# A change to a kernel

A Trainium2 kernel in raw Bass for eight cores. Each change is traced through the code before it is run; then its result is given, and at the end why.

## The inputs

From the reference program:

~~~python
kernel_name = 'mk_seq_postln_d1_jaxref_1024_54949a'
def setup_inputs(seed: int = 0):
    np.random.seed(seed)
    _w = jnp.asarray
    def _L0_attn_setup():
        import jax, jax.numpy as jnp
        import numpy as np
        DT = 1.0
        N_HEAD = 16
        key = jax.random.key(seed)
        ks = jax.random.split(key, 10)
        B, T, D = (2, 2048, 1024)
        s = 1.0 / np.sqrt(D)
        return {'x': jax.random.normal(ks[0], (B, T, D), dtype=jnp.float32), 'Wq': jax.random.uniform(ks[1], (D, D), jnp.float32, -s, s), 'bq': jnp.zeros((D,), jnp.float32), 'Wk': jax.random.uniform(ks[2], (D, D), jnp.float32, -s, s), 'bk': jnp.zeros((D,), jnp.float32), 'Wv': jax.random.uniform(ks[3], (D, D), jnp.float32, -s, s), 'bv': jnp.zeros((D,), jnp.float32), 'Wo': jax.random.uniform(ks[4], (D, D), jnp.float32, -s, s), 'bo': jnp.zeros((D,), jnp.float32), 'alpha': jnp.float32(0.01)}
    _L0_attn_in = _L0_attn_setup()
    def _L0_ffn_setup():
        import jax, jax.numpy as jnp
        import numpy as np
        BLOCK = 16
        _GRID = jnp.array([0.0, 0.5, 1.0, 1.5, 2.0, 3.0, 4.0, 6.0], dtype=jnp.float32)
        _MID = jnp.array([0.25, 0.75, 1.25, 1.75, 2.5, 3.5, 5.0], dtype=jnp.float32)
        def fp4_quant_dequant(x):
            shape = x.shape
            xb = x.reshape(shape[:-1] + (shape[-1] // BLOCK, BLOCK))
            scale = jnp.max(jnp.abs(xb), axis=-1, keepdims=True) / 6.0
            scale = jnp.maximum(scale, jnp.float32(1e-12))
            xn = xb / scale
            idx = jnp.searchsorted(_MID, jnp.abs(xn))
            q = _GRID[idx] * jnp.sign(xn) * scale
            return q.reshape(shape)
        def fp4_linear(x, w):
            xq = fp4_quant_dequant(x)
            wq = fp4_quant_dequant(w)
            return jnp.einsum('bsk,nk->bsn', xq, wq)
        key = jax.random.key(seed)
        k1, k2, k3, k4 = jax.random.split(key, 4)
        H, I = (1024, 2816)
        x = jax.random.normal(k1, (4, 4096, H), dtype=jnp.float32)
        w_gate = jax.random.normal(k2, (I, H), dtype=jnp.float32) * 0.02
        w_up = jax.random.normal(k3, (I, H), dtype=jnp.float32) * 0.02
        w_down = jax.random.normal(k4, (H, I), dtype=jnp.float32) * 0.02
        return {'x': x, 'w_gate': w_gate, 'w_up': w_up, 'w_down': w_down}
    _L0_ffn_in = _L0_ffn_setup()
    _d = {
        "L0_attn_x": _L0_attn_in["x"],
        "L0_attn_Wq": _L0_attn_in["Wq"],
        "L0_attn_bq": _L0_attn_in["bq"],
        "L0_attn_Wk": _L0_attn_in["Wk"],
        "L0_attn_bk": _L0_attn_in["bk"],
        "L0_attn_Wv": _L0_attn_in["Wv"],
        "L0_attn_bv": _L0_attn_in["bv"],
        "L0_attn_Wo": _L0_attn_in["Wo"],
        "L0_attn_bo": _L0_attn_in["bo"],
        "L0_attn_alpha": _L0_attn_in["alpha"],
        "L0_ffn_w_gate": _L0_ffn_in["w_gate"],
        "L0_ffn_w_up": _L0_ffn_in["w_up"],
        "L0_ffn_w_down": _L0_ffn_in["w_down"],
    }
    _x0 = _d["L0_attn_x"]
    _d["L0_attn_x"] = jax.random.normal(jax.random.fold_in(jax.random.key(seed), 1), (8, 2048, 1024), dtype=_x0.dtype)
    del _x0
    return _d
~~~

## The kernel

This version passes the check below. Parts that the changes do not touch are left out, as marked.

~~~python
import numpy as np
import concourse.bass as bass
import concourse.mybir as mybir
from concourse.bass_utils import run_bass_kernel_spmd
from contextlib import ExitStack
F32 = mybir.dt.float32
BF16 = mybir.dt.bfloat16
U16 = mybir.dt.uint16
AF = mybir.ActivationFunctionType
ALU = mybir.AluOpType
AX = mybir.AxisListType
T = 2048
D = 1024
NP = 8
NTT = T // 128
NCT = D // 128
QC = 512
NQC = T // QC
I_FF = 2816
HF = I_FF // 2
NIT = I_FF // 128
EPS = 1e-5
S_MUL = 2.0 ** 63 / 6.0
S_MIN = 1e-12 * 2.0 ** 63
X_MUL = (1.0 - 2.0 ** -24) * 2.0 ** -63
Q_MUL = 2.0 ** 63
class Sem:
    def __init__(self, nc, es, name):
        self.h = es.enter_context(nc.semaphore(name))
        self.n = 0
class Tok:
    def __init__(self, sem, at, seq):
        self.sem = sem
        self.at = at
        self.seq = seq
        self.val = None
class Prog:
    ENGS = ("tensor", "vector", "scalar", "gpsimd", "sync")
    def __init__(self):
        self.ops = {e: [] for e in self.ENGS}
        self.own = {}
        self.seq = 0
    def op(self, eng, at, fn, waits=(), sem=None, k=1, signal=True):
        self.seq += 1
        if sem is None and signal:
            sem = self.own[eng]
        tok = Tok(sem, at, self.seq) if sem is not None else None
        waits = [t for t in waits if t is not None]
        for t in waits:
            assert (t.at, t.seq) < (at, self.seq), (eng, t.at, at)
        self.ops[eng].append((at, self.seq, fn, waits, sem, k, tok))
        return tok
    def finish(self):
        for eng in self.ENGS:
            self.ops[eng].sort(key=lambda o: (o[0], o[1]))
            for (_, _, _, _, sem, k, tok) in self.ops[eng]:
                if sem is not None:
                    sem.n += k
                    tok.val = sem.n
    def emit(self, eng, e):
        done = {}
        for (_, _, fn, waits, sem, k, _) in self.ops[eng]:
            need = {}
            for t in waits:
                if t.val > need.get(t.sem, (0,))[0]:
                    need[t.sem] = (t.val, t.sem.h)
            for s, (v, h) in need.items():
                if v > done.get(s, 0):
                    e.wait_ge(h, v)
                    done[s] = v
            i = fn(e)
            if sem is not None:
                i.then_inc(sem.h, k)
def build_program():
    nc = bass.Bass("TRN2", target_bir_lowering=False)
    dram = lambda n, s, dt=F32, kind="ExternalInput": nc.dram_tensor(n, s, dt, kind=kind).ap()
# ... lines 77 to 101 left out
    with es:
        for e, n in (("tensor", "sT"), ("vector", "sV"), ("scalar", "sA"), ("gpsimd", "sG")):
            p.own[e] = Sem(nc, es, n)
        sem = lambda n: Sem(nc, es, n)
        sems = lambda n, k: [Sem(nc, es, f"{n}{i}") for i in range(k)]
        BASE = 16384
        KB = 1024
        def sb(name, cols, dt, off):
            size = cols * (4 if dt == F32 else 2)
            assert off % 32 == 0 and BASE + off + size <= 229344, (name, off, size)
            return nc.alloc_sbuf_tensor_at(name, [128, cols], dt, offset=BASE + off).ap()
        O_C = 0
        O_X = 17 * KB
        O_AT = O_X + 32 * KB
        O_R1 = O_AT + 32 * KB
        O_R2 = O_R1 + 44 * KB
        O_EV = O_R2 + 48 * KB
        O_QZ = O_EV + 10 * KB
        bqs = sb("bqs", NCT, F32, O_C)
        bq8 = sb("bq8", NCT, F32, O_C + 32)
        bks = sb("bks", NCT, F32, O_C + 64)
        aneg = sb("aneg", 1, F32, O_C + 96)
        nhalf = sb("nhalf", 1, F32, O_C + 128)
        stat = sb("stat", 64, F32, O_C + 384)
        one33 = sb("one33", 128, BF16, O_C + 640)
        bo33 = sb("bo33", D, BF16, O_C + 1 * KB)
        bvb = sb("bvb", D, F32, O_C + 5 * KB)
        tab = sb("tab", 1944, F32, O_C + 9 * KB)
        xT = sb("xTs", NCT * T, BF16, O_X).rearrange("p (q c t) -> p q c t", q=NQC, t=QC)
        attnT = sb("attnT", NP * T, BF16, O_AT).rearrange("p (c t) -> p c t", t=T)
        wqk = [[sb(f"wqk{s}{w}", NCT * 128, BF16, O_R1 + (2 * s + w) * 2 * KB)
                .rearrange("p (c m) -> p c m", m=128) for w in range(2)] for s in range(2)]
        wvs = sb("wvs", NCT * 512, BF16, O_R1 + 8 * KB).rearrange("p (c m) -> p c m", m=512)
        VW = NTT * 4 * 144
        Vt = [sb("V0", VW, BF16, O_R1 + 16 * KB), sb("V1", VW, BF16, O_R2)]
        VV = [v.rearrange("p (k n d) -> p k n d", n=4, d=144) for v in Vt]
        KT = [sb("KT0", T, BF16, O_R1 + 34 * KB), sb("KT1", T, BF16, O_R2 + 18 * KB)]
        QR = [[sb(f"Q{i}{n}", QC, BF16, o + n * KB) for n in range(4)]
              for i, o in enumerate((O_R2 + 22 * KB, O_R2 + 26 * KB, O_R1 + 38 * KB))]
        PTR = 5
        PT = [sb(f"PT{i}", 2 * QC, BF16, O_R2 + (30 + 2 * i) * KB) for i in range(PTR)]
        SD = [sb(f"SD{i}", 2 * QC, F32, O_R2 + (40 + 4 * i) * KB) for i in range(2)]
        AVs = [[sb(f"AV{h}{i}", QC, F32, O_EV + (4 * i + 2 * h) * KB) for h in range(2)]
               for i in range(2)]
        recD = sb("recD", QC, F32, O_EV + 8 * KB)
        cD = sb("cD", 8, F32, O_C + 192)
        cR = sb("cR", 8, F32, O_C + 224)
        wst = [sb(f"wst{i}", HF, F32, O_QZ + 5632 * i) for i in range(2)]
        wqo = [sb(f"wqo{i}", HF, BF16, O_QZ + 11264 + 2816 * i) for i in range(2)]
        wtr = [sb(f"wtr{i}", HF, BF16, O_QZ + 16896 + 2816 * i) for i in range(2)]
        qr = sb("qr", 88, F32, O_QZ + 22528)
        qs = sb("qs", 88, F32, O_QZ + 22880)
        ring = [sb(f"ring{i}", D, F32, O_X + 4 * KB * i) for i in range(4)]
        wo = sb("wos", NCT * D, BF16, O_X + 16 * KB).rearrange("p (c d) -> p c d", d=D)
        wdT = sb("wdT", NIT * D, BF16, O_X + 20 * KB).rearrange(
            "p (q i d) -> p q i d", i=NIT, d=128)
        wgT = sb("wgT", NIT * D, BF16, O_R1).rearrange("p (n c i) -> p n c i", c=NCT, i=128)
        wuT = sb("wuT", NIT * D, BF16, O_R1 + 44 * KB).rearrange(
            "p (n c i) -> p n c i", c=NCT, i=128)
        O_Z = O_R1 + 88 * KB
        x1qT = [sb(f"x1qT{i}", D, BF16, O_Z + 2 * KB * i).rearrange(
            "p (c t) -> p c t", t=128) for i in range(2)]
        hb = [sb(f"hb{i}", HF, F32, O_Z + 4 * KB + 5632 * i) for i in range(3)]
        hq = [sb(f"hq{i}", HF, BF16, O_Z + 20992 + 2816 * i) for i in range(2)]
        hqT = [sb(f"hqT{i}", I_FF, BF16, O_Z + 26624 + 5632 * i).rearrange(
            "p (i t) -> p i t", t=128) for i in range(2)]
        wrow = [sb(f"wrow{i}", D, F32, O_QZ + 4 * KB * i) for i in range(5)] + ring
        W_SLOT = [5, 6, 7, 8] + [(0, 1, 2, 3, 4, 5)[k % 6] for k in range(NTT - 4)]
        assert O_QZ == O_Z + 14 * KB
        stat2 = sb("stat2", 64, F32, O_C + 3 * KB)
        sg = [sb(f"sg{i}", QC, F32, O_C + 5 * KB + 2 * KB * i) for i in range(2)]
        x1q = [sb(f"x1q{i}", D, BF16, O_C + 9 * KB + 2 * KB * i) for i in range(2)]
        junk = sb("junk", D, BF16, O_C + 13 * KB)
        fr = sb("fr", 88, F32, O_C + 15 * KB)
        fs = sb("fs", 88, F32, O_C + 15 * KB + 384)
        ps = es.enter_context(nc.psum_tensor("ps", [128, 4096], F32)).ap()
        sc_ps = [ps[:, 1024 * i:1024 * (i + 1)] for i in range(3)]
        ps_ab = [ps[:, 3072:3584], ps[:, 3584:4096]]
# ... lines 180 to 182 left out
        TE, DV, AC, PO, SP = "tensor", "vector", "scalar", "gpsimd", "sync"
        op = p.op
        def quant_chain(src, xn, o, F, r, s):
# ... lines 186 to 192 left out
            return [
                (1.22 * k, lambda e: e.tensor_reduce(
                    out=r, in_=blk(src), axis=AX.X, op=ALU.max, apply_absolute_value=True)),
                (0.22, lambda e: e.tensor_scalar(
                    out=s, in0=r, scalar1=S_MUL, scalar2=S_MIN, op0=ALU.mult, op1=ALU.max)),
                (0.56 * k, lambda e: e.reciprocal(out=r, in_=s)),
                (1.23 * k, lambda e: e.scalar_tensor_tensor(
                    out=blk(xn), in0=blk(src), scalar=X_MUL, in1=bc(r),
                    op0=ALU.mult, op1=ALU.mult)),
                (0.69 * k, lambda e: e.tensor_scalar(
                    out=u, in0=hi, scalar1=32.0, scalar2=None, op0=ALU.add)),
                (0.43 * k, lambda e: e.tensor_scalar(
                    out=u, in0=u, scalar1=0xFFC0, scalar2=None, op0=ALU.bitwise_and)),
                (1.23 * k, lambda e: e.scalar_tensor_tensor(
                    out=blk(o), in0=blk(o), scalar=Q_MUL, in1=bc(s),
                    op0=ALU.mult, op1=ALU.mult)),
            ]
        d_x = sems("dX", 4)
# ... lines 211 to 213 left out
        def load_x(c, a):
            t_x[c] = op(PO, a, lambda e: e.dma_start(
                out=xT[:, c], in_=xT_h[c].rearrange("p (c t) -> p c t", t=QC)),
                sem=d_x[c], k=16)
        def load_qk(hp, a, free):
            s = hp % 2
            for w, h in ((0, wq_h), (1, wk_h)):
                t_w[hp] = op(PO, a, lambda e, w=w, h=h: e.dma_start(
                    out=wqk[s][w], in_=h[hp].rearrange("p (c m) -> p c m", m=128)),
                    [free], sem=d_w[s], k=16)
        def load_v(g, a, free):
            t_v[g] = op(PO, a, lambda e: e.dma_start(
                out=wvs, in_=wv_h[g].rearrange("p (c m) -> p c m", m=512)),
                [free], sem=d_v, k=16)
        load_qk(0, -104, None)
        load_x(0, -103)
        load_v(0, -102, None)
        load_x(1, -101)
        load_x(2, -100)
        load_x(3, -99)
        load_qk(1, -98, None)
        d_c = sem("dC")
        for dst, src in ((bqs, bq_h), (bks, bk_h), (aneg, al_h)):
            t_c = op(SP, -100, lambda e, dst=dst, src=src: e.dma_start(out=dst, in_=src),
                     sem=d_c, k=16)
        bof = sb("bof", D, F32, O_R2 + 40 * KB)
        boh = sb("boh", D, F32, O_R2 + 44 * KB)
        d_b = sem("dB")
        t_b = op(SP, -96, lambda e: e.dma_start(out=bvb, in_=bv_h), [t_x[0]], sem=d_b, k=16)
        d_o = sem("dO")
        for r0 in (0, 32):
            t_o = op(SP, -96, lambda e, r0=r0: e.dma_start(
                out=bof[r0:r0 + 1, :], in_=bo_h), [t_x[0]], sem=d_o, k=16)
        iota = lambda c0, pat, base, cm: op(
            PO, -97, lambda e: e.iota(out=tab[:, c0[0]:c0[1]], pattern=pat, base=base,
                                      channel_multiplier=cm,
                                      allow_small_or_imprecise_dtypes=True))
        iota((0, 384), [[1, 384]], -128, -1)
        iota((384, 896), [[1, 512]], 0, 0)
        iota((896, 1408), [[-1, 512]], 511, 0)
        iota((1408, 1664), [[-1, 256]], 255, 0)
        iota((1664, 1920), [[1, 256]], 0, 0)
        iota((1920, 1932), [[128, 12]], 128, -1)
        op(PO, -97, lambda e: e.memset(nhalf, -0.5))
        t_i = iota((1932, 1944), [[128, 12]], 1, 1)
        for v in Vt:
            t_one = op(DV, -95.5, lambda e, v=v: e.memset(
                v.rearrange("p (k d) -> p k d", d=72)[:, :, 64:72], 1.0))
        op(DV, -95.5, lambda e: e.memset(one33, 1.0))
        op(DV, -95.5, lambda e: e.tensor_scalar(
            out=bq8, in0=bqs, scalar1=0.125, scalar2=None, op0=ALU.mult), [t_c])
        t1 = op(DV, -95.5, lambda e: e.tensor_scalar(
            out=aneg, in0=aneg, scalar1=-1.0, scalar2=None, op0=ALU.mult), [t_c])
        t2 = op(DV, -95.5, lambda e: e.scalar_tensor_tensor(
            out=tab, in0=tab, scalar=-1.0, in1=tab, op0=ALU.mult, op1=ALU.max), [t_i])
        t3 = op(AC, -95, lambda e: e.activation(
            out=tab, in_=tab, func=AF.Exp, scale=aneg[:, 0:1]), [t1, t2])
        t_tab = op(DV, -94, lambda e: e.tensor_scalar(
            out=tab[:, 384:1920], in0=tab[:, 384:1920], scalar1=0.125, scalar2=None,
            op0=ALU.mult), [t3])
        toep = tab[:, 0:384]
        strB = tab[:, 384:896]
        strA = tab[:, 896:1408]
        strM = tab[:, 1408:1920]
        sclB = tab[:, 1920:1932]
        sclA = tab[:, 1932:1944]
        b0 = op(DV, -94.0, lambda e: e.memset(bo33[0:64, :], 0.0))
        b1 = op(DV, -93.8, lambda e: e.tensor_copy(out=bo33[0:1, :], in_=bof[0:1, :]),
                [b0, t_o])
        b2 = op(DV, -93.7, lambda e: e.tensor_copy(out=bo33[32:33, :], in_=bof[32:33, :]),
                [b1])
        b3 = op(DV, -93.6, lambda e: e.tensor_copy(out=boh[32:33, :], in_=bo33[32:33, :]), [b2])
        t_bo = op(DV, -93.5, lambda e: e.tensor_tensor(
            out=bo33[32:33, :], in0=bof[32:33, :], in1=boh[32:33, :], op=ALU.subtract), [b3])
        units = [(hp, qc) for hp in range(NP) for qc in range(NQC)]
        NU = len(units)
        def at(u, j):
            return 16 * u + j
# ... lines 292 to 297 left out
        BUF = [(j - (j > 7)) % 2 for j in range(16)]
        durs = []
        def dv(a, dur, fn, waits):
            durs.append((a, dur))
            return op(DV, a, fn, waits)
# ... lines 303 to 308 left out
        first_jobs.append(("Q", 0, 2))
        jobs = {u: [] for u in range(NU)}
        jobs[0] = [("K", 1, 0), ("K", 1, 1)]
        jobs[1] = [("Q", 0, 3), ("K", 1, 2)]
        jobs[2] = [("Q", 1, 0), ("K", 1, 3)]
        jobs[3] = [("Q", 1, 1)]
        vj = [("V", 1, t) for t in range(NTT)]
        for u in range(NU - 2):
            if u < 16:
                jobs[u] += vj[:1]
# ... lines 319 to 328 left out
        PB, DB = 4, 5
# ... lines 330 to 339 left out
        def put_proj(job, keys, bi=PB):
# ... lines 341 to 351 left out
            for i in range(NCT):
# ... lines 353 to 362 left out
                last = i == NCT - 1
                tok = op(TE, kk, fn, ft + need if i == 0 else [], signal=last)
            ke = kk + 0.1
            if kind == "V":
                f = dv(ke, 0.69, lambda e: e.tensor_tensor(
                    out=VV[g][:, tt].rearrange("p n (h d) -> p n h d", d=72)[:, :, :, 0:64],
                    in0=pt.rearrange("p (n h d) -> p n h d", n=4, h=2),
                    in1=bvb[:, g * 512:(g + 1) * 512].rearrange("p (n h d) -> p n h d", n=4, h=2),
                    op=ALU.add), [tok, t_b])
                v_tok[(g, tt)] = f
            elif kind == "K":
                f = dv(ke, 0.75, lambda e: e.tensor_scalar(
                    out=KT[hp % 2][:, c * 512:(c + 1) * 512], in0=pt,
                    scalar1=bks[:, hp:hp + 1], scalar2=None, op0=ALU.add),
                    [tok, t_c, slot_last.get(hp - 2)])
                k_tok[(hp, c)] = f
            else:
                if bi == PB:
                    ke += 2.2
                qs_ = QR[(4 * hp + c) % 3]
                old = q_last.get(4 * hp + c - 3)
                f = op(AC, ke, lambda e: e.activation(
                    out=qs_[0], in_=pt, func=AF.Identity,
                    bias=bq8[:, hp:hp + 1], scale=0.125), [tok, t_tab, old])
                q_tok[(hp, c, 0)] = f
                for n, ok, st in ((3, True, strM), (1, c > 0, strB), (2, c < 3, strA)):
                    if ok:
                        ke += 0.05
                        f = dv(ke, 0.75, lambda e, n=n, st=st: e.scalar_tensor_tensor(
                            out=qs_[n], in0=pt, scalar=bqs[:, hp:hp + 1], in1=st,
                            op0=ALU.add, op1=ALU.mult), [f, old])
                        q_tok[(hp, c, n)] = f
            bfree[bi] = ([f], ke)
# ... lines 396 to 398 left out
            if kind == "V" and g == 0 and tt == NTT - 1:
                load_v(1, ke + 0.1, tok)
        def score(u, kt, half, n, q0, q1, out, a, need, signal):
            hp, r0 = units[u][0], 64 * half
            return op(TE, a, lambda e: e.matmul(
                out=out, lhsT=KT[hp % 2][r0:r0 + 64, kt * 128:(kt + 1) * 128],
                rhs=QR[u % 3][n][r0:r0 + 64, q0:q1], start=True, stop=True,
                tile_position=(r0, 0)), need, signal=signal)
        def put_score(u, j, nominal):
            hp, qc = units[u]
# ... lines 409 to 425 left out
            if need_d:
# ... lines 427 to 429 left out
                tok = d_a[0] = score(u, 4 * qc + b, h, 0, q0, q0 + 256,
                                     dt[:, 256 * h:256 * h + 256], k0, need_d, True)
            if st[0] == "N":
                order = (1, 0) if j % 4 == 0 else (0, 1)
                for half in order:
                    tk = score(u, st[1], half, n, 0, 512, pt[:, half * 512:half * 512 + 512],
                               k0, need if half == order[0] else [], half == order[1])
            else:
                q0 = 256 if j == 3 else 0
                for i, k in enumerate(st[1:]):
                    for half in range(2):
                        c0 = 512 * half + 256 * i
                        tk = score(u, k, half, n, q0, q0 + 256, pt[:, c0:c0 + 256], k0,
                                   need if i + half == 0 else [], i + half == 2)
            s_tok[(u, j)] = (tk, k0)
            free_at[buf] = 1e9
            if j % 4 == 1:
                n = b // 2
                old = sd_exp[n]
                km = max(k0 + 0.3, old.at + 0.02 if old is not None else -1e9)
                x0 = 128 * (1 - b % 2)
                f = dv(km, 0.69, lambda e: e.tensor_tensor(
                    out=SD[n][:, 512 * (b % 2):512 * (b % 2) + 512].rearrange(
                        "p (h q) -> p h q", h=2),
                    in0=dt.rearrange("p (h q) -> p h q", h=2),
                    in1=toep[:, x0:x0 + 256].unsqueeze(1).broadcast_to([128, 2, 256]),
                    op=ALU.mult), [tok, t_tab, old, t_bo if u == 0 else None])
                bfree[DB] = ([f], km)
                s_tok[(u, 8 * n + 7)] = (f, km)
            slot_last[hp] = tk
            q_last[u] = tk
        d_a = [None]
        pt_n = [0]
        pt_free = [None] * PTR
        evac = {}
        norm = {}
        ex_last = [-50.0]
        av_at = [-50.0]
        def put_exp(u, j):
            hp, qc = units[u]
            st = steps[u][j]
            exp_put.add((u, j))
            tok, a0 = s_tok[(u, j)]
            k0 = max(ex_last[0] + 0.02, at(u, j) + 1.0, a0 + 0.05)
            ri = pt_n[0] % PTR
            pt_n[0] += 1
            if pt_free[ri] is not None:
                k0 = max(k0, pt_free[ri].at + 0.02)
            ex_last[0] = k0
            need = [tok, pt_free[ri], t_tab]
            if st[0] == "D":
                f = op(AC, k0, lambda e: e.activation(
                    out=PT[ri], in_=SD[j // 8], func=AF.Exp), need)
                sd_exp[j // 8] = f
            else:
                src = sc_ps[BUF[j]]
                if st[0] == "N":
                    m = 4 * qc - st[1] - 1 if st[1] < 4 * qc else st[1] - 4 * qc - 4
                    scl = (sclB if st[1] < 4 * qc else sclA)[:, m:m + 1]
                    f = op(AC, k0, lambda e: e.activation(
                        out=PT[ri], in_=src, func=AF.Exp, scale=scl), need)
                else:
                    for i in range(2):
                        m = 1 - i if j == 3 else i
                        scl = (sclB if j == 3 else sclA)[:, m:m + 1]
                        part = lambda t, i=i: t.rearrange("p (h q) -> p h q", h=2)[
                            :, :, 256 * i:256 * i + 256]
                        f = op(AC, k0, lambda e, scl=scl, part=part: e.activation(
                            out=part(PT[ri]), in_=part(src), func=AF.Exp, scale=scl),
                            need if i == 0 else [], signal=i == 1)
                free_tok[BUF[j]], free_at[BUF[j]] = [f], k0
            g = hp // 4
            first, last = j == 0, j == 15
            need = [f] + [v_tok[(g, k)] for k in st[1:]] + [t_one if u == 0 and first else None]
            ka = max([k0 + (2.6 if first else 0.5), av_at[0] + 0.02]
                     + [t.at + 0.02 for t in need if t is not None])
            if first and u > 0:
                need = need + evac[u - 1]
                ka = max([ka] + [t.at + 0.02 for t in evac[u - 1]])
            if st[0] == "N":
                prods = [(h, st[1], 512 * h, 0, 512) for h in range(2)]
            else:
                q0 = 256 if j in (3, 15) else 0
                prods = [(h, k, 512 * h + 256 * i if st[0] == "F" else 256 * h + 512 * i, q0, 256)
                         for i, k in enumerate(st[1:]) for h in range(2)]
            for i, (h, k, c0, q0, w) in enumerate(prods):
                tok = op(TE, ka, lambda e, h=h, k=k, c0=c0, q0=q0, w=w: e.matmul(
                    out=ps_ab[h][:, q0:q0 + w], lhsT=VV[g][:, k, hp % 4, 8 * h:8 * h + 128],
                    rhs=PT[ri][:, c0:c0 + w], start=first, stop=j > 12,
                    skip_group_check=True), need if i == 0 else [], signal=i == len(prods) - 1)
            av_at[0] = ka
            pt_free[ri] = tok
            av_last[hp] = tok
            if last:
                put_norm(u, ka, tok)
        d_n1 = sem("dN1")
        d_n2 = sem("dN2")
        d_n3 = sem("dN3")
        d_n4 = sem("dN4")
        recip = [None]
        def put_norm(u, ka, av):
            hp, qc = units[u]
            s = u % 2
            ev = []
            for half in range(2):
                ev.append(dv(ka + 0.1 + 0.01 * half, 0.68, lambda e, half=half: e.tensor_copy(
                    out=AVs[s][half], in_=ps_ab[half]), [av, norm.get(u - 2)]))
            evac[u] = ev
            for half, row in enumerate((64, 56)):
                t1 = op(PO, ka + 0.5, lambda e, half=half, row=row: e.dma_start(
                    out=den_d[s:s + 1, half * QC:(half + 1) * QC],
                    in_=AVs[s][half][row:row + 1, :]), ev, sem=d_n1, k=16)
            t2 = op(PO, ka + 0.6, lambda e: e.dma_start(
                out=cD, in_=den_d[s].rearrange("(p j) -> p j", j=8)), [t1, recip[0]],
                sem=d_n2, k=16)
            kr = ka + 8.0 if u < NU - 1 else ka + 19.0
            t3 = dv(kr, 0.15, lambda e: e.reciprocal(out=cR, in_=cD), [t2, rec_st[0]])
            recip[0] = t3
            t4 = op(PO, kr + 0.1, lambda e: e.dma_start(
                out=rec_d[s].rearrange("(p j) -> p j", j=8), in_=cR), [t3], sem=d_n3, k=16)
            rec_st[0] = t4
            for half in range(2):
                t5 = op(PO, kr + 0.2, lambda e, half=half: e.dma_start(
                    out=recD[64 * half:64 * half + 64, :],
                    in_=rec_d[s:s + 1, half * QC:(half + 1) * QC].broadcast_to([64, QC])),
                    [t4, norm.get(u - 1)], sem=d_n4, k=16)
            km = ka + 18.0 if u < NU - 1 else ka + 33.0
            for half in range(2):
                lo = slice(64 * half, 64 * half + 64)
                norm[u] = dv(km + 0.1 * half, 0.68, lambda e, half=half, lo=lo: e.tensor_tensor(
                    out=attnT[lo, hp, qc * QC:(qc + 1) * QC], in0=AVs[s][half][lo, :],
                    in1=recD[lo, :], op=ALU.mult), [t5])
        rec_st = [None]
        for i, job in enumerate(first_jobs):
            put_proj(job, [-48.0 + 2.0 * i] * 8, bi=(4, 5, 0, 1, 2, 3)[i % 6])
        for i in range(2):
            free_tok[i] = bfree[2 * i][0] + bfree[2 * i + 1][0]
            free_at[i] = max(bfree[2 * i][1], bfree[2 * i + 1][1])
        exps = [(u, j) for u in range(NU) for j in range(16)]
        xi = 0
        def drain(cond):
            nonlocal xi
            while cond():
                put_exp(*exps[xi])
                xi += 1
        seq = []
        for u in range(NU):
            for j in range(16):
                if steps[u][j][0] != "D":
                    seq.append((at(u, j) - 0.98, "S", u, j))
            n = len(jobs[u])
            for i, job in enumerate(jobs[u]):
                b_ = at(u, 4 * (i * 4 // n) + 0.6)
                seq.append((b_, "P", job, [b_ + x for x in (0, 0, 0, 1, 1, 1, 2, 2)]))
        seq.sort(key=lambda t: t[0])
        for nominal, kind, a_, b_ in seq:
            if kind == "P":
                put_proj(a_, b_)
            else:
                drain(lambda: free_at[BUF[b_]] > 1e8
                      or a_ > 0 and b_ % 4 == 0 and (a_ - 1, 8 * (b_ // 8) + 7) not in exp_put)
                put_score(a_, b_, nominal)
        drain(lambda: xi < len(exps))
        A_END = ex_last[0] + 4.0
        t_attn = [norm[u] for u in range(NU - 4, NU)]
        wg_r = wg_h.rearrange("(n q) c -> n q c", q=128)
        wu_r = wu_h.rearrange("(n q) c -> n q c", q=128)
# ... lines 597 to 608 left out
        U_US, P_US = 1.27, 0.95
# ... lines 610 to 612 left out
        def fill_gaps(slack):
            t, i, out, ka = t_of(-18.0), 0, [], -18.0
            while i < len(durs) and durs[i][0] <= ka:
                i += 1
            for _, _, F in chunks:
                for d, _ in quant_chain(wst[0][:, 0:F], wst[0][:, 0:F], wqo[0][:, 0:F], F, qr, qs):
                    while i < len(durs) and t + d > t_of(durs[i][0]) + slack:
                        t = max(t, t_of(durs[i][0])) + durs[i][1]
                        ka = durs[i][0]
                        i += 1
                    nk = durs[i][0] if i < len(durs) else 1e9
                    ka = max(ka + 1e-5, min(k_of(t), nk - 0.005))
                    out.append((ka, k_of(t)))
                    t += d
            return out, k_of(t)
        for slack in (0.2, 0.4, 0.6, 0.8, 1.0, 1.5, 2.0, 3.0, 5.0, 8.0):
            places, q_end = fill_gaps(slack)
            if q_end < at(NU - 1, 2):
                break
        places = iter(places)
# ... lines 633 to 635 left out
        def w_load(k, a):
            src, _, F = chunks[k]
            loads[k] = op(SP, a, lambda e: e.dma_start(out=wst[k % 2][:, 0:F], in_=src),
                          [w_read.get(k - 2), t_x[3] if k < 2 else None],
                          sem=d_wl[k % 2], k=16)
        w_load(0, -40.0)
        w_load(1, -39.9)
        prev = None
        for k, (src, dst, F) in enumerate(chunks):
# ... lines 645 to 647 left out
            for n, (dur, fn) in enumerate(quant_chain(x, x, o, F, qr, qs)):
# ... lines 649 to 651 left out
                if n == 4:
                    need.append(w_tr.get(k - 2))
                prev = op(DV, nxt[0], fn, need)
                nxt = next(places, (nxt[0] + 1e-5, q_end))
                cur = nxt[0]
                if n == 4:
                    w_read[k] = prev
                    if k + 2 < len(chunks):
                        w_load(k + 2, cur)
            t3 = wtr[s][:, 0:F].rearrange("p (c i) -> p c i", i=128)
            w_tr[k] = op(SP, cur + 0.1, lambda e, t3=t3, o=o: e.dma_start_transpose(
                out=t3, in_=o), [prev, w_st.get(k - 2)], sem=d_wt[s], k=16)
            w_st[k] = op(SP, cur + 5.0, lambda e, dst=dst, s=s, F=F: e.dma_start(
                out=dst, in_=wtr[s][:, 0:F]), [w_tr[k]], sem=d_ws[s], k=16)
        W_DONE = cur + 5.0
        t_ws = [w_st[len(chunks) - 2], w_st[len(chunks) - 1]]
        t_wgu = [w_st[2 * NIT - 2], w_st[2 * NIT - 1]]
        assert W_DONE < A_END, (W_DONE, A_END, slack)
        X0 = A_END + 10.0
        SLOT = 0.222
        gate = t_attn + [prev] + t_ws + [av_last[NP - 1]]
        pe_gate = list(free_tok[0]) + list(free_tok[1])
        started = set()
        def fop(eng, a, fn, waits=(), sem=None, k=1, signal=True):
            waits = list(waits)
            if eng not in started:
                started.add(eng)
                waits += gate if eng == SP else pe_gate
            return op(eng, a, fn, waits, sem=sem, k=k, signal=signal)
        d_wo = sem("dWO")
        t_pj = proj_last["all"]
        t_wo = op(PO, at(30, 9), lambda e: e.dma_start(
            out=wo, in_=wo_h.rearrange("p (c d) -> p c d", d=D)), [t_pj], sem=d_wo, k=16)
        SEG = [(0, 4), (4, 4), (8, 3), (11, 4), (15, 4), (19, 3)]
# ... lines 686 to 713 left out
        class Chain:
            def __init__(self, ready, ops, done):
                self.ready = ready
                self.ops = ops
                self.toks = []
                self.done = done
                self.end = None
            def step(self):
                dur, fn, extra = self.ops[len(self.toks)]
                a = max(dve[0], self.ready)
                tk = fop(DV, a, fn, [self.toks[-1] if self.toks else fchain[0]] + extra())
                fchain[0] = tk
                self.toks.append(tk)
                dve[0] = a + dur
                if len(self.toks) == len(self.ops):
                    self.end = dve[0]
                    queue.remove(self)
                    self.done(tk, dve[0])
        def fill(until):
            while queue:
                c = queue[0]
                a = max(dve[0], c.ready)
                if a + c.ops[len(c.toks)][0] * 0.5 > until:
                    return
                c.step()
        def urgent(t, dur, fn, waits):
            fill(t)
            a = max([t, dve[0]] + [w.at + 0.001 for w in waits if w is not None])
            tk = fop(DV, a, fn, waits)
            dve[0] = a + dur
            return tk, a + dur
        def force(c, n):
            while len(c.toks) < n:
                queue[0].step()
        junk_tok = [None]
        ln_n = [0]
        def layer_norm(x, t, tk):
            st = 8 * (ln_n[0] % 8)
            ln_n[0] += 1
            c = lambda i: stat[:, st + i:st + i + 1]
            a1 = fop(AC, t, lambda e: e.activation(
                out=junk, in_=x, func=AF.Identity, accum_out=c(0)), [tk, junk_tok[0]])
            a2 = fop(AC, t + 0.01, lambda e: e.activation(
                out=junk, in_=x, func=AF.Square, accum_out=c(1)), [a1])
            junk_tok[0] = a2
            t += 2.2
            ts = lambda o, i, m, b_: (lambda e: e.tensor_scalar(
                out=c(o), in0=c(i), scalar1=m, scalar2=b_, op0=ALU.mult, op1=ALU.add))
            tt = lambda o, i, j, f: (lambda e: e.tensor_tensor(
                out=c(o), in0=c(i), in1=j, op=f))
            g1 = fop(PO, t, ts(2, 0, -1.0 / D, 0.0), [a2])
            g2 = fop(PO, t, ts(3, 1, 1.0 / D, EPS), [g1])
            g3 = fop(PO, t, tt(4, 2, c(2), ALU.mult), [g2])
            g4 = fop(PO, t, tt(5, 3, c(4), ALU.subtract), [g3])
            g5 = fop(PO, t, tt(6, 5, nhalf, ALU.pow), [g4])
            g6 = fop(PO, t, tt(7, 2, c(6), ALU.mult), [g5])
            n = fop(AC, t + 2.4, lambda e: e.activation(
                out=x, in_=x, func=AF.Identity, scale=c(6), bias=c(7)), [g6])
            return n, t + 3.7
        ln_w = [0]
        ln_done = [None] * 4
        def layer_norm_w(x, tk):
            o = 16 * (ln_w[0] % 4)
            ln_w[0] += 1
            c = lambda i, j=1: stat2[:, o + i:o + i + j]
            for h in range(2):
                tk, t = urgent(dve[0], 0.6, lambda e, h=h: e.bn_stats(
                    out=c(6 * h, 6), in_=x[:, 512 * h:512 * h + 512]), [tk, ln_done[o // 16]])
            tk, t = urgent(t, 0.1, lambda e: e.bn_aggr(out=c(12, 2), in_=c(0, 12)), [tk])
            tk, t = urgent(t, 0.1, lambda e: e.tensor_scalar(
                out=c(0), in0=c(12), scalar1=-1.0, scalar2=None, op0=ALU.mult), [tk])
            tk, t = urgent(t, 0.1, lambda e: e.tensor_scalar(
                out=c(1), in0=c(13), scalar1=EPS, scalar2=None, op0=ALU.add), [tk])
            tk = fop(PO, t + 0.05, lambda e: e.tensor_tensor(
                out=c(14), in0=c(1), in1=nhalf, op=ALU.pow), [tk])
            tk = fop(PO, t + 0.06, lambda e: e.tensor_tensor(
                out=c(15), in0=c(0), in1=c(14), op=ALU.mult), [tk])
            t += 1.0
            n = fop(AC, t + 0.05, lambda e: e.activation(
                out=x, in_=x, func=AF.Identity, scale=c(14), bias=c(15)), [tk])
            ln_done[o // 16] = n
            return n, t + 1.3
        y_free = [(None, 0.0), (None, 0.0)]
        y_n = [0]
        pe = [X0]
        w_free = {i: None for i in range(9)}
        x1_st = {}
        w_last = [None]
        def job_w(tt):
            s = W_SLOT[tt]
            row = wrow[s]
            if tt < 4:
                a = at(30, 1)
                ld = op(SP, a, lambda e: e.dma_start(out=row, in_=x_r[tt]),
                        [t_pj], sem=d_wl2[s], k=16)
            else:
                a = max(X0 - 8.0, pe[0] - 12.0,
                        w_free[s].at + 0.01 if w_free[s] else 0.0)
                ld = op(SP, a, lambda e: e.dma_start(out=row, in_=x_r[tt]),
                        [w_free[s]] if w_free[s] else [prev] + t_ws, sem=d_wl2[s], k=16)
            y = y_n[0] % 2
            y_n[0] += 1
            t0 = max(pe[0], y_free[y][1] + 0.01, a + 0.1)
            ya = ps_y[y]
            need = [t_wo, y_free[y][0], norm[NU - 4 + tt // 4], t_bo]
            for c in range(2):
                fop(TE, t0, lambda e, c=c: e.matmul(
                    out=ya[:, c * 512:(c + 1) * 512], lhsT=one33[0:33, :],
                    rhs=bo33[0:33, c * 512:(c + 1) * 512], start=True, stop=False),
                    need if c == 0 else [], signal=False)
            for i in range(NCT):
                for c in range(2):
                    last = i == NCT - 1 and c == 1
                    tk = fop(TE, t0, lambda e, i=i, c=c: e.matmul(
                        out=ya[:, c * 512:(c + 1) * 512],
                        lhsT=attnT[:, i, tt * 128:(tt + 1) * 128],
                        rhs=wo[:, i, c * 512:(c + 1) * 512],
                        start=False, stop=(i == NCT - 1)), [], signal=last)
            pe[0] = t0 + 18 * SLOT
            w_last[0] = tk
            rt, t = urgent(pe[0] + 0.05, 1.25, lambda e: e.tensor_tensor(
                out=row, in0=ya, in1=row, op=ALU.add), [tk, ld])
            y_free[y] = (rt, t)
            nt, t = layer_norm_w(row, rt)
            sv = fop(PO, t + 0.1, lambda e: e.dma_start(out=x1_r[tt], in_=row),
                     [nt], sem=d_ws2[s], k=16)
            x1_st[tt] = (sv, t + 3.5)
# ... lines 841 to 843 left out
        def take_ring():
            s = ring_n[0] % 3
            ring_n[0] += 1
            old = ring_user[s]
            if old is None:
                return s, w_free[6 + s]
            if isinstance(old, Chain):
                force(old, 5)
                return s, old.toks[4]
            return s, old
# ... lines 854 to 857 left out
        def start_x1(tt, t):
# ... lines 859 to 867 left out
            def done_(tok, t_):
                b_ = max([t_ + 0.05] + ([xt_last[tt - 2].at + 0.01] if tt >= 2 else []))
                x1q_tr[tt] = fop(SP, b_, lambda e: e.dma_start_transpose(
                    out=x1qT[q], in_=x1q[q]), [tok, xt_last.get(tt - 2)],
                    sem=d_xt[q], k=16)
                xt_at[tt] = b_ + 6.0
            ch = quant_chain(row, row, x1q[q], D, fr, fs)
            ex = [lambda: [ld], lambda: [], lambda: [], lambda: [],
                  lambda: [x1q_tr.get(tt - 2)], lambda: [], lambda: []]
            c = Chain(max(a, ts) + 5.0, [(d, f, x) for (d, f), x in zip(ch, ex)], done_)
            queue.append(c)
            x1_chain[tt] = c
            ring_user[s] = c
        HB_WAS = ((), (0,), (0, 1))
        HQ_WAS = ((1, 2), (2,))
        HQT_WAS = ((3, 4), (4,))
# ... lines 884 to 891 left out
        def segment(tt, ci, xt):
# ... lines 893 to 896 left out
            F = nn * 128
            half = ci // 3
            c0 = (n0 - 11 * half) * 128
            if ci % 3 == 0:
                h_n[0] += 1
# ... lines 902 to 905 left out
            for k_, (wT, pst, tw) in enumerate(((wgT, ps_g, t_wg), (wuT, ps_u, t_wu))):
                for i in range(NCT):
                    need = []
                    if i == 0:
                        need = [xt, tw[ci], silu_tok.get(n_ - 2) if k_ == 0
                                else mul_tok.get(n_ - 2)]
                        t0 = max([t0] + [w.at + 0.001 for w in need if w is not None])
                    last = i == NCT - 1
# ... lines 914 to 935 left out
                def done_(tok, t_):
                    fr_ = d_last.get(tt - 2)
                    b_ = max(t_ + 0.05, fr_.at + 0.01 if fr_ else 0.0)
                    was = [w_free[i] for i in HQT_WAS[tt % 2]] if tt < 2 else []
                    hq_tr[idx] = fop(SP, b_, lambda e: e.dma_start_transpose(
                        out=hqT[tt % 2][:, 11 * half:11 * half + 11, :], in_=hq[q]),
                        [tok, fr_] + was, sem=d_ht[half][tt % 2], k=16)
                    hq_at[idx] = b_ + 8.0
# ... lines 944 to 953 left out
        def job_g(tt):
            force(x1_chain[tt], 7)
            if tt >= 2:
                force(hcs[2 * tt - 3], 7)
            pe[0] = max(pe[0], xt_at[tt])
            for ci in range(6):
                tk = segment(tt, ci, x1q_tr[tt])
            xt_last[tt] = tk
# ... lines 962 to 1052 left out
        LAG = 1
# ... lines 1054 to 1060 left out
        END = pe[0] + 100.0
        for r in sorted(out_last):
            op(SP, END, lambda e, r=r: e.wait_ge(d_rs[r].h, d_rs[r].n), [], signal=False)
        for f in d_fin:
            op(SP, END, lambda e, f=f: e.wait_ge(f.h, f.n), [], signal=False)
        p.finish()
        with nc.Block() as block:
            @block.tensor
            def _(e):
                p.emit("tensor", e)
            @block.vector
            def _(e):
                p.emit("vector", e)
            @block.scalar
            def _(e):
                p.emit("scalar", e)
            @block.gpsimd
            def _(e):
                p.emit("gpsimd", e)
            @block.sync
            def _(e):
                p.emit("sync", e)
    return nc
def kernel(L0_attn_x, L0_attn_Wq, L0_attn_bq, L0_attn_Wk, L0_attn_bk,
# ... lines 1085 to 1088 left out
    B = x.shape[0]
    def pairs(w):
        return f32(np.asarray(w).T.reshape(NCT, 128, NP, 128).transpose(2, 1, 0, 3)
                   .reshape(NP, 128, NCT * 128))
    ins = {
# ... lines 1094 to 1100 left out
        "bv_b": f32(np.tile(np.asarray(L0_attn_bv).reshape(1, D), (128, 1))),
        "bo_b": f32(np.asarray(L0_attn_bo).reshape(1, D)),
        "alpha_b": f32(np.tile(np.asarray(L0_attn_alpha).reshape(1, 1), (128, 1))),
# ... lines 1104 to 1113 left out
~~~

## The check

Each version is built for the chip and then run in the instruction-level simulator with its race detector on. The run must end, and the outputs must be finite and agree with the reference within bounds. A version can fail by a data race, a semaphore race, a deadlock, NaN or inf, wrong values, a read of memory that it has not written, or a refusal by the build. The simulator fills memory that was never written with NaN and refuses most reads of bytes that still belong to an earlier tile.

## Change 1, to the kernel above

~~~diff
--- before.py
+++ after.py
@@ -146,6 +146,7 @@
         recD = sb("recD", QC, F32, O_EV + 8 * KB)
         cD = sb("cD", 8, F32, O_C + 192)
         cR = sb("cR", 8, F32, O_C + 224)
+        one8 = sb("one8", 8, F32, O_C + 256)
         wst = [sb(f"wst{i}", HF, F32, O_QZ + 5632 * i) for i in range(2)]
         wqo = [sb(f"wqo{i}", HF, BF16, O_QZ + 11264 + 2816 * i) for i in range(2)]
         wtr = [sb(f"wtr{i}", HF, BF16, O_QZ + 16896 + 2816 * i) for i in range(2)]
@@ -255,6 +256,7 @@
         iota((1664, 1920), [[1, 256]], 0, 0)
         iota((1920, 1932), [[128, 12]], 128, -1)
         op(PO, -97, lambda e: e.memset(nhalf, -0.5))
+        op(PO, -97, lambda e: e.memset(one8, 1.0))
         t_i = iota((1932, 1944), [[128, 12]], 1, 1)
         for v in Vt:
             t_one = op(DV, -95.5, lambda e, v=v: e.memset(
@@ -503,8 +505,9 @@
             need = [f] + [v_tok[(g, k)] for k in st[1:]] + [t_one if u == 0 and first else None]
             ka = max([k0 + (2.6 if first else 0.5), av_at[0] + 0.02]
                      + [t.at + 0.02 for t in need if t is not None])
+            own = [[], []]
             if first and u > 0:
-                need = need + evac[u - 1]
+                own = [[t] for t in evac[u - 1]]
                 ka = max([ka] + [t.at + 0.02 for t in evac[u - 1]])
             if st[0] == "N":
                 prods = [(h, st[1], 512 * h, 0, 512) for h in range(2)]
@@ -516,7 +519,8 @@
                 tok = op(TE, ka, lambda e, h=h, k=k, c0=c0, q0=q0, w=w: e.matmul(
                     out=ps_ab[h][:, q0:q0 + w], lhsT=VV[g][:, k, hp % 4, 8 * h:8 * h + 128],
                     rhs=PT[ri][:, c0:c0 + w], start=first, stop=j > 12,
-                    skip_group_check=True), need if i == 0 else [], signal=i == len(prods) - 1)
+                    skip_group_check=True), (need if i == 0 else []) + (own[h] if i < 2 else []),
+                    signal=i == len(prods) - 1)
             av_at[0] = ka
             pt_free[ri] = tok
             av_last[hp] = tok
@@ -542,18 +546,19 @@
             t2 = op(PO, ka + 0.6, lambda e: e.dma_start(
                 out=cD, in_=den_d[s].rearrange("(p j) -> p j", j=8)), [t1, recip[0]],
                 sem=d_n2, k=16)
-            kr = ka + 8.0 if u < NU - 1 else ka + 19.0
-            t3 = dv(kr, 0.15, lambda e: e.reciprocal(out=cR, in_=cD), [t2, rec_st[0]])
+            kr = ka + 2.1
+            t3 = op(PO, kr, lambda e: e.tensor_tensor(
+                out=cR, in0=one8, in1=cD, op=ALU.divide), [t2, rec_st[0]])
             recip[0] = t3
             t4 = op(PO, kr + 0.1, lambda e: e.dma_start(
                 out=rec_d[s].rearrange("(p j) -> p j", j=8), in_=cR), [t3], sem=d_n3, k=16)
             rec_st[0] = t4
             for half in range(2):
-                t5 = op(PO, kr + 0.2, lambda e, half=half: e.dma_start(
+                t5 = op(PO, kr + (0.2 if u < NU - 1 else 22.0), lambda e, half=half: e.dma_start(
                     out=recD[64 * half:64 * half + 64, :],
                     in_=rec_d[s:s + 1, half * QC:(half + 1) * QC].broadcast_to([64, QC])),
                     [t4, norm.get(u - 1)], sem=d_n4, k=16)
-            km = ka + 18.0 if u < NU - 1 else ka + 33.0
+            km = ka + {NU - 1: 33.0, NU - 2: 38.0}.get(u, 18.0)
             for half in range(2):
                 lo = slice(64 * half, 64 * half + 64)
                 norm[u] = dv(km + 0.1 * half, 0.68, lambda e, half=half, lo=lo: e.tensor_tensor(
@@ -780,15 +785,15 @@
                 tk, t = urgent(dve[0], 0.6, lambda e, h=h: e.bn_stats(
                     out=c(6 * h, 6), in_=x[:, 512 * h:512 * h + 512]), [tk, ln_done[o // 16]])
             tk, t = urgent(t, 0.1, lambda e: e.bn_aggr(out=c(12, 2), in_=c(0, 12)), [tk])
-            tk, t = urgent(t, 0.1, lambda e: e.tensor_scalar(
-                out=c(0), in0=c(12), scalar1=-1.0, scalar2=None, op0=ALU.mult), [tk])
-            tk, t = urgent(t, 0.1, lambda e: e.tensor_scalar(
-                out=c(1), in0=c(13), scalar1=EPS, scalar2=None, op0=ALU.add), [tk])
-            tk = fop(PO, t + 0.05, lambda e: e.tensor_tensor(
+            tk = fop(PO, t + 0.05, lambda e: e.tensor_scalar(
+                out=c(1), in0=c(13), scalar1=1.0, scalar2=EPS, op0=ALU.mult, op1=ALU.add), [tk])
+            tk = fop(PO, t + 0.06, lambda e: e.tensor_tensor(
                 out=c(14), in0=c(1), in1=nhalf, op=ALU.pow), [tk])
-            tk = fop(PO, t + 0.06, lambda e: e.tensor_tensor(
-                out=c(15), in0=c(0), in1=c(14), op=ALU.mult), [tk])
-            t += 1.0
+            tk = fop(PO, t + 0.07, lambda e: e.tensor_tensor(
+                out=c(0), in0=c(12), in1=c(14), op=ALU.mult), [tk])
+            tk = fop(PO, t + 0.08, lambda e: e.tensor_scalar(
+                out=c(15), in0=c(0), scalar1=-1.0, scalar2=0.0, op0=ALU.mult, op1=ALU.add), [tk])
+            t += 1.4
             n = fop(AC, t + 0.05, lambda e: e.activation(
                 out=x, in_=x, func=AF.Identity, scale=c(14), bias=c(15)), [tk])
             ln_done[o // 16] = n
~~~

### Trace

1. Hunks in order.
 - New tile `one8`, 8 F32 columns at `O_C + 256`.
 - A gpsimd memset of `one8` at key -97, before `t_i`.
 - First AV matmuls of a unit: the `evac[u-1]` waits are split by half. This touches `ps_ab[0]` and `ps_ab[1]`.
 - `put_norm`: the reciprocal moves from vector to a gpsimd divide at `ka + 2.1`. `t4` and `t5` move with it, and the last unit's `t5` is at `kr + 22.0`. `km` becomes 38.0 for unit 30. This touches `cD`, `cR`, `rec_d`, `recD`, `d_n1`..`d_n4`, `sG` and `sV`.
 - `layer_norm_w`: two vector ops go away, and four gpsimd ops work on `stat2`.

2. Does `one8` overlap anything? It takes bytes 256 to 287 after `O_C`. `cR` is 224 to 255, `stat` starts at 384, and `nhalf` is 128 to 131. The offset is a multiple of 32. No printed tile is there. Lines 180-182 are unseen and are not judged.

3. Is the memset ordered before the first divide? GpSimd queue order is not relied on here, so a chain is looked for. The memset increments `sG` before `t_i` does, since both have key -97 and the memset has the smaller seq. `t2 = op(DV, -95.5, ..., [t_i])` waits for a count that contains it. Then `t3`, `t_tab`, the exps (`need = [tok, pt_free[ri], t_tab]`), the AV matmuls and the copies `ev` follow. `t1` waits on `ev`, `t2` on `t1`, and the divide on `t2`. The first read is therefore behind the memset. All 128 partitions and 8 columns are written.

4. Is the divide legal? Both inputs and the output are F32 SBUF tiles [128, 8], and nothing lies in PSUM, which GpSimd could not reach. The kernel already runs `ALU.pow` in a gpsimd `tensor_tensor`. The Trainium skill does not say whether `divide` is taken there, so a small risk stays. The value is 1/den, the same as before.

5. Split waits. For "N", `prods` is h=0 then h=1. For the other forms the inner loop is over h, so i=0 is h=0 and i=1 is h=1. `own[h] if i < 2` thus gives matmul 0 `ev[0]` and matmul 1 `ev[1]`. The h=0 write goes to columns 3072..3583, bank 6, while the vector copy of half 1 may still read 3584..4095, bank 7. The PSUM page of the Trainium skill puts a collision on one bank and quadrant, and these are two banks. Later products of either half follow in the tensor queue, where matmuls complete in order. `ka` is still raised above both evac keys, so the assert in `op` holds.

6. Key order of `t5`, which decides between build and assert. For units below 31, `t5.at = ka_u + 2.3` and it waits on `norm[u-1]`, last key `ka_{u-1} + 18.1`. A unit is 16 keys. With j=15, `k0` is `at(u,15)+1.0 = 16u+16`, and `ka` is 16u+16.5. Unit 1: t5 at 34.8, norm[0] at 34.6. Unit 15: 274.8 against 274.6. Unit 30: `ka`=496.5, t5 498.8, norm[29] 480.5+18.1=498.6. The margin is 0.2. Could a late `ka_{u-1}` break it? The j=0 delay of 2.6 is absorbed by j=3. The j=15 exp reads the SD product, whose key is set from the score at j=13, nearly four keys earlier. The ring of five PT tiles frees four to five keys earlier. The printed terms give a steady 16. Part of `put_score` is left out and no drift is assumed.

7. Unit 31: `ka`=512.5, t5 at 512.5+2.1+22.0=536.6. `norm[30]` has keys 534.5 and 534.6, below it. `norm[31]` is at 545.5. Unit 30's own `t5` at 498.8 precedes its norm. Every wait points to a smaller key and each queue is sorted by key, so no cycle of waits can form.

8. Buffers of the normalisation, now without the vector reciprocal.
 - `cD`: `t2[u]` waits on `recip[0]`, the previous divide.
 - `cR`: the divide waits on `rec_st[0]`, the previous `t4`, and `t4` waits on the divide by `sG`.
 - `rec_d[s]`: does `t4[u]` overwrite it before `t5[u-2]` has read it? `t4` <- divide <- `t2` <- `t1` <- `ev[u]` <- `norm[u-2]` <- `t5[u-2]`. This holds.
 - `den_d[s]`: the same chain runs back to `t2[u-2]`.
 - `recD`: `t5[u]` waits on `norm[u-1]`, its reader. For unit 31 that is the delayed `norm[30]`.

9. Semaphores. `d_n2`: the divide waits for its 16(u+1), and the next `t2` waits on that divide, so no later increment can meet the wait. `d_n3`: the next `t4` is behind a divide that waited for the previous one. `d_n4`: two DMAs add 32, `norm[u]` waits for the full sum, and `t5[u+1]` waits on `norm[u]`. `d_n1`: the wait of `t2[u-1]` stands earlier in the same gpsimd queue than `t1[u]`. `sG` and `sV` values are recounted in `finish` after the sort.

10. Late `norm[30]` and its readers. `job_w` rows 8 to 11 need `norm[30]`, key 534.6. `ex_last` is about 512, so `X0` is about 526, and each job adds 18*0.222=4.0. In ascending order row 8 starts at 558 or later. Rows 12 up need `norm[31]`, whose offset is unchanged. The tiles laid over `AVs` and `recD` (`hb`) come after the sync `gate`, which holds `norm[28..31]`. Its latest key is still that of `norm[31]`, so the SP asserts do not tighten. AVs[0] is not refilled after unit 30. The gap filler sees a shorter vector load.

11. `layer_norm_w`, row 0, o=0. `bn_aggr` writes c12 (mean) and c13 (variance). GpSimd: c1=c13+EPS, c14=c1^-0.5, c0=c12*c14, c15=-c0. Scale is rstd and bias is -mean*rstd, as before. Each op waits on the one before. Overwriting c0 and c1 is behind `bn_aggr`, which read them, through `tk`. The slot's reuse at row 4 has `bn_stats` wait on `ln_done`, the activation that ends the chain. Keys t+0.05..0.08 rise, the activation is at t+1.45, and the store is later still. `nhalf` was written at key -97.

12. Weighing. The riskiest new access is the unordered-looking rewrite of `rec_d[s]`, closed by `[av, norm.get(u - 2)]` on the copies. The remaining doubts are the 0.2 key margin of `t5` and whether gpsimd takes `divide`. Neither leads to a failure on the printed lines. The forecast is a pass.

Verdict before the run: it passes the check (chance of passing: 84 in 100).

### Result

The version was refused by the build.

~~~text
AssertionError: tensor_tensor on nc.gpsimd: divide with in0 dt.float32, in1 dt.float32 and out dt.float32 has no Pool-engine datapath: with a floating-point out the Pool engine runs only pow, or add, subtract and mult on floating-point inputs (neuron-cc: NCC_IBIR766 "the Pool engine only supports pow/add/subtract/mult for float TensorTensor", or NCC_IXCG966 / NCC_IXCG083 when in0 is a 32- or 64-bit integer); use nc.vector.tensor_tensor
  line 1082, in build_program: @block.gpsimd
  line 1084, in _: p.emit("gpsimd", e)
  line 71, in emit: i = fn(e)
  line 550, in <lambda>: t3 = op(PO, kr, lambda e: e.tensor_tensor(
~~~

## Trying a fix

Step 4 left open whether gpsimd takes `divide`; the message refuses it at line 550, added by change 1, for F32 `one8`, `cD`, `cR`. The repair must keep 1/`cD` on gpsimd by an allowed operation: `pow` with exponent -1.0 in `one8`. No other printed gpsimd call divides.

~~~diff
--- before.py
+++ after.py
@@ -257,5 +257,5 @@
         iota((1920, 1932), [[128, 12]], 128, -1)
         op(PO, -97, lambda e: e.memset(nhalf, -0.5))
-        op(PO, -97, lambda e: e.memset(one8, 1.0))
+        op(PO, -97, lambda e: e.memset(one8, -1.0))
         t_i = iota((1932, 1944), [[128, 12]], 1, 1)
         for v in Vt:
@@ -549,5 +549,5 @@
             kr = ka + 2.1
             t3 = op(PO, kr, lambda e: e.tensor_tensor(
-                out=cR, in0=one8, in1=cD, op=ALU.divide), [t2, rec_st[0]])
+                out=cR, in0=cD, in1=one8, op=ALU.pow), [t2, rec_st[0]])
             recip[0] = t3
             t4 = op(PO, kr + 0.1, lambda e: e.dma_start(
~~~

The message lists `pow` among the accepted operations, and the layer norms already run it on gpsimd with F32 operands. The denominators are sums of exponentials, so positive, and their power -1 is the reciprocal. Tiles, waits, counts and keys stay the same. The refusal came in `emit`, so every key assert in `op` had already passed. What remains is a small rounding difference and a race that the build refusal hid. Chance of passing: 88 in 100.

The patched version passed the check.

The patched version passes, so the check takes `pow` with exponent -1.0 on gpsimd and its values stay within the bounds; it was not run on a chip. The patch cures the fault. It adds no wait and gives up no part of the change: the reciprocal stays on gpsimd, and waits and keys stand. The printed code shows no other place to mend.

## Why change 1 failed

The rule comes from the build message: a Pool `tensor_tensor` with a floating-point output runs only pow, or add, subtract and mult on floating-point inputs. Before the change the reciprocal was a vector instruction, `e.reciprocal(out=cR, in_=cD)`, which that rule does not govern. `op` only stores the lambda, so the refusal waits for `fn(e)` in `emit`. Operand order matters in the cure: `in0` is the base, as in `tt(6, 5, nhalf, ALU.pow)`.

On a chip. The build refuses this version, so no program exists and nothing reaches a chip.

The trace in hindsight. Step 4 reached the right line and closed it wrongly. It argued from "The kernel already runs `ALU.pow` in a gpsimd `tensor_tensor`" and left `divide` as "a small risk". One ALU operation does not vouch for another on that engine. The printed gpsimd `tensor_tensor` calls of the kernel before the change use only `mult`, `subtract` and `pow`. Whoever knows the Pool operation list could have named the refusal from that line. Step 12 then said that neither doubt leads to a failure on the printed lines, which is false for `divide`.

Step 6 has a wrong number: for unit 15 `ka` is 256.5, so `t5` is at 258.8 and `norm[14]` at 258.6. The pair 274.8 and 274.6 belongs to unit 16. The margin of 0.2 is unchanged, and the patched version keeps those keys.

The split evac waits, the `rec_d` chain and the `layer_norm_w` rewrite are also in the patched version, which passed.

To carry over. When an instruction moves from vector to gpsimd, check its ALU operation together with its dtypes against what the Pool engine runs: by this message, a float-output `tensor_tensor` there takes pow, or add, subtract and mult on float inputs, and not divide. A different operation already used on that engine proves nothing about the new one.
